# Wider PSUM rotation for spreading the batch-norm table, and a new order for the GpSimd zero fills around the inverse root

A Trainium2 kernel in raw Bass, reviewed for correctness before it was run.

## The reference

~~~python
import numpy as np
import jax
import jax.numpy as jnp
def _softmax(x, axis=-1):
    return jax.nn.softmax(x, axis=axis)
def _gelu(x):
    return jax.nn.gelu(x, approximate=True)
def _silu(x):
    return jax.nn.silu(x)
def _sigmoid(x):
    return jax.nn.sigmoid(x)
def _layernorm(x, axis=-1, eps=1e-05):
    m = jnp.mean(x, axis=axis, keepdims=True)
    v = jnp.var(x, axis=axis, keepdims=True)
    return (x - m) / jnp.sqrt(v + eps)
def _scatter_add(tgt, idx, src, axis=0):
    return tgt.at[idx].add(src)
def _segment_sum(src, seg, n):
    return jax.ops.segment_sum(src, seg, n)
kernel_name = 'mk_adj_resnorm_d2_adj_r2_7bc189'
def setup_inputs(seed: int=0):
    np.random.seed(seed)
    _w = jnp.asarray
    def _rec_inputs():
        import jax
        import jax.numpy as jnp
        _gk = jax.random.key(seed)
        x = -0.000125 + 0.9999 * jax.random.normal(jax.random.fold_in(_gk, 1), (128, 64, 512), jnp.float32)
        _w = (1.0 + jnp.arange(64, dtype=jnp.float32)) ** (-0.5)
        _w = _w / _w.mean()
        _pij = jnp.clip(0.125 * _w[:, None] * _w[None, :], 0.0, 1.0)
        _a = jax.random.uniform(jax.random.fold_in(_gk, 2), (128, 64, 64)) < _pij
        _a = jnp.logical_or(_a, jnp.swapaxes(_a, -1, -2))
        _a = jnp.logical_or(_a, jnp.eye(64, dtype=bool))
        _af = _a.astype(jnp.float32)
        _af = _af * jax.random.uniform(jax.random.fold_in(_gk, 3), (128, 64, 64), jnp.float32, 0.05, 0.999994)
        adj = _af
        return (x, adj)
    x, adj = _rec_inputs()
    def _L0_gnn_setup():
        import jax, jax.numpy as jnp
        import numpy as np
        B, N, H, E = (64, 256, 512, 4)
        BN_EPS = 1e-05
        key = jax.random.key(seed)
        ks = jax.random.split(key, 6)
        x = jax.random.normal(ks[0], (B, N, H), dtype=jnp.float32)
        adj = jax.random.uniform(ks[1], (B, N, N), dtype=jnp.float32)
        stdv = 1.0 / np.sqrt(H)
        expert_w = jax.random.uniform(ks[2], (E, H, H), minval=-stdv, maxval=stdv, dtype=jnp.float32)
        r_std = 1.0 / np.sqrt(H)
        router_w = jax.random.uniform(ks[3], (H, E), minval=-r_std, maxval=r_std, dtype=jnp.float32)
        router_b = jax.random.uniform(ks[4], (E,), minval=-r_std, maxval=r_std, dtype=jnp.float32)
        bn_gamma = jnp.ones((E, H), dtype=jnp.float32)
        bn_beta = jnp.zeros((E, H), dtype=jnp.float32)
        return {'x': x, 'adj': adj, 'router_w': router_w, 'router_b': router_b, 'expert_w': expert_w, 'bn_gamma': bn_gamma, 'bn_beta': bn_beta}
    _L0_gnn_all = _L0_gnn_setup()
    _L0_gnn_in = {k: v for k, v in _L0_gnn_all.items() if k in ('router_w', 'router_b', 'expert_w', 'bn_gamma', 'bn_beta')}
    del _L0_gnn_all
    def _L1_gnn_setup():
        import jax, jax.numpy as jnp
        import numpy as np
        NUM_HEADS = 16
        key = jax.random.key(seed)
        ks = jax.random.split(key, 7)
        B, N, D = (16, 256, 512)
        return {'x': jax.random.normal(ks[0], (B, N, D), dtype=jnp.float32), 'spatial_encoding': jax.random.normal(ks[1], (B, N, N), dtype=jnp.float32), 'edge_encoding': jax.random.normal(ks[2], (B, N, N), dtype=jnp.float32), 'Wq': jax.random.normal(ks[3], (D, D), dtype=jnp.float32) * D ** (-0.5), 'Wk': jax.random.normal(ks[4], (D, D), dtype=jnp.float32) * D ** (-0.5), 'Wv': jax.random.normal(ks[5], (D, D), dtype=jnp.float32) * D ** (-0.5), 'Wo': jax.random.normal(ks[6], (D, D), dtype=jnp.float32) * D ** (-0.5)}
    _L1_gnn_all = _L1_gnn_setup()
    _L1_gnn_in = {k: v for k, v in _L1_gnn_all.items() if k in ('Wq', 'Wk', 'Wv', 'Wo')}
    del _L1_gnn_all
    return {'x': x, 'adj': adj, 'L0_gnn_router_w': _L0_gnn_in['router_w'], 'L0_gnn_router_b': _L0_gnn_in['router_b'], 'L0_gnn_expert_w': _L0_gnn_in['expert_w'], 'L0_gnn_bn_gamma': _L0_gnn_in['bn_gamma'], 'L0_gnn_bn_beta': _L0_gnn_in['bn_beta'], 'L1_gnn_Wq': _L1_gnn_in['Wq'], 'L1_gnn_Wk': _L1_gnn_in['Wk'], 'L1_gnn_Wv': _L1_gnn_in['Wv'], 'L1_gnn_Wo': _L1_gnn_in['Wo']}
def reference(x, adj, L0_gnn_router_w, L0_gnn_router_b, L0_gnn_expert_w, L0_gnn_bn_gamma, L0_gnn_bn_beta, L1_gnn_Wq, L1_gnn_Wk, L1_gnn_Wv, L1_gnn_Wo):
    import jax
    import jax.numpy as jnp
    def _L0_gnn_ref(x, adj, router_w, router_b, expert_w, bn_gamma, bn_beta):
        import jax, jax.numpy as jnp
        import numpy as np
        B, N, H, E = (64, 256, 512, 4)
        BN_EPS = 1e-05
        scores = x.mean(axis=1) @ router_w + router_b
        top1 = jnp.argmax(scores, axis=-1)
        n_exp = expert_w.shape[0]
        W = expert_w[top1]
        support = jnp.einsum('bnh,bhk->bnk', x, W)
        out = jnp.einsum('bnm,bmk->bnk', adj, support)
        s = jax.ops.segment_sum(out.sum(axis=1), top1, num_segments=n_exp)
        ss = jax.ops.segment_sum((out * out).sum(axis=1), top1, num_segments=n_exp)
        cnt = jax.ops.segment_sum(jnp.ones_like(top1, dtype=out.dtype), top1, num_segments=n_exp) * out.shape[1]
        cnt = jnp.maximum(cnt, 1.0)[:, None]
        mean = s / cnt
        var = ss / cnt - mean * mean
        m = mean[top1][:, None, :]
        inv = jax.lax.rsqrt(var[top1][:, None, :] + BN_EPS)
        y = (out - m) * inv * bn_gamma[top1][:, None, :] + bn_beta[top1][:, None, :]
        return jax.nn.relu(y)
    def _L1_gnn_ref(x, spatial_encoding, edge_encoding, Wq, Wk, Wv, Wo):
        import jax, jax.numpy as jnp
        import numpy as np
        NUM_HEADS = 16
        B, N, D = x.shape
        H = NUM_HEADS
        hd = D // H
        scale = D ** (-0.5)
        def split_heads(t):
            return t.reshape(B, N, H, hd).transpose(0, 2, 1, 3)
        q = split_heads(x @ Wq.T)
        k = split_heads(x @ Wk.T)
        v = split_heads(x @ Wv.T)
        bias = (spatial_encoding + edge_encoding)[:, None]
        a = jnp.einsum('bhnd,bhmd->bhnm', q, k) * scale + bias
        row_nonzero = jnp.any(a != 0, axis=-1, keepdims=True)
        a = jnp.where(row_nonzero, a, -jnp.inf)
        p = jax.nn.softmax(a, axis=-1)
        p = jnp.where(jnp.isnan(p), 0.0, p)
        o = jnp.einsum('bhnm,bhmd->bhnd', p, v)
        o = o.transpose(0, 2, 1, 3).reshape(B, N, D)
        return o @ Wo.T
    x = _layernorm(x + _L0_gnn_ref(x, adj, L0_gnn_router_w, L0_gnn_router_b, L0_gnn_expert_w, L0_gnn_bn_gamma, L0_gnn_bn_beta), axis=-1)
    x = _layernorm(x + _L1_gnn_ref(x, adj, adj, L1_gnn_Wq, L1_gnn_Wk, L1_gnn_Wv, L1_gnn_Wo), axis=-1)
    return x
_drawn_inputs = setup_inputs
def setup_inputs(seed=0):
    import zlib
    import numpy as np
    out = dict(_drawn_inputs(seed))
    spreads = {'L0_gnn_bn_gamma': (1.0, 0.2), 'L0_gnn_bn_beta': (0.0, 0.1)}
    factors = {}
    for name, (base, spread) in spreads.items():
        noise = np.random.default_rng([zlib.crc32(name.encode()), seed]).standard_normal(out[name].shape)
        drawn = base * np.exp(spread * noise) if base else spread * noise
        out[name] = jnp.asarray(drawn.astype(out[name].dtype))
    for name, factor in factors.items():
        out[name] = (out[name] * factor).astype(out[name].dtype)
    return out
~~~

## The kernel before

This version passed the check below.

Parts that the change does not touch are left out, as marked.

~~~python
from contextlib import ExitStack
import numpy as np
import concourse.bass as bass
from concourse import mybir
from concourse.bass import ds
F32 = mybir.dt.float32
F32R = mybir.dt.float32r
I32 = mybir.dt.int32
ALU = mybir.AluOpType
ACT = mybir.ActivationFunctionType
AX = mybir.AxisListType
P = 128
RING1 = 4
RINGZ = 4
EPS = 1e-5
class Quad:
    def __init__(self, k, i=None, unroll=1):
        self.k, self.i, self.unroll = k, i, unroll
    def __add__(self, n):
        return Quad(self.k + n, self.i, self.unroll)
    def value(self, per_quad, extra=0):
        if self.i is None:
# ... lines 23 to 44 left out
def graph_layers(nc, x, adj, adjT, router_w, router_b, expert_w, gammaT, betaT, wqT, wkT, wvT, woT, out):
    B, N, D = x.shape
    E = expert_w.shape[0]
    H = 16
    HD = D // H
    C = D // P
    HC = P // HD
    NQ = B // 4
    SLOTS = B + E
    TILES = SLOTS // 2
    YG = C * N
    BIG = max(B + 1, P + 1) * YG
    SCALE = float(D) ** -0.5
# ... lines 58 to 62 left out
    z_dram = nc.dram_tensor("z_scratch", [B + SLOTS, N, D], F32, kind="Internal").ap()
    z_q = z_dram[0:B].rearrange("(q t g) n d -> q (g n) t d", t=2, g=2)
    outer = ExitStack()
    with outer:
        def sem(name):
            return outer.enter_context(nc.semaphore(name))
        ps = outer.enter_context(nc.psum_tensor("ps", [P, 8, 512], F32))
        def sb(stack, name, shape, dt=F32):
            return stack.enter_context(nc.sbuf_tensor(name, shape, dt))
# ... lines 72 to 78 left out
        def part(*shape):
# ... lines 80 to 84 left out
            return big[:, at:at + n].rearrange(f"p ({' '.join(names)}) -> p {' '.join(names)}", **dict(zip(names, shape)))
        tab = part(2, E, D)
        kz = [part(C, 4, HC * N) for p in range(2)]
        vz = [part(2, H // 2, 2, 2 * HD) for p in range(2)]
        zx = part(2, 2, D)
        passing = used[0]
# ... lines 91 to 95 left out
        def load_zx(sp, q):
            row = ds(q.value(1), 1)
            sp.dma_start(zx[:, 0, :, :], z_q[row].rearrange("a p t d -> (a p) t d")).then_inc(zx_loaded, 16)
            sp.dma_start(zx[:, 1, :, :], x_q[row].rearrange("a p t d -> (a p) t d")).then_inc(zx_loaded, 16)
        with ExitStack() as st:
            x_in = [big[:, (NQ - RING1 + m) * 4 * YG:(NQ - RING1 + m + 1) * 4 * YG].rearrange("p (t d) -> p t d", t=2)
                    for m in range(RING1)]
            z_sums = sb(st, "z_sums", [P, E, D])
            raw = z_sums[:, 0:2, :]
            zs = sb(st, "zs", [P, RINGZ, D])
            square = sb(st, "square", [P, D])
            early = zs[:].rearrange("p t d -> p (t d)")
            aT = early[:, 0:RING1 * 2 * (P + 2)].rearrange("p (m t n) -> p m t n", m=RING1, t=2)
            xsum = early[:, RINGZ * D - C * B:].rearrange("p (c b) -> p c b", c=C)
            assert RING1 * 2 * (P + 2) + B + SLOTS + C * B <= RINGZ * D
            yh = sb(st, "yh", [P, 2, C, P], F32R)
            yl = sb(st, "yl", [P, 2, C, P], F32R)
            rw = sb(st, "rw", [P, C, E])
            rb = sb(st, "rb", [B, E])
            gT = sb(st, "gT", [P, C, E])
            bT = sb(st, "bT", [P, C, E])
            ones = sb(st, "ones", [P, 1])
            eid = sb(st, "eid", [P, 2, E])
            slot_id_i = sb(st, "slot_id_i", [P, SLOTS], I32)
            graph_id_i = sb(st, "graph_id_i", [P, 1], I32)
            graph_id = sb(st, "graph_id", [P, 2])
            score = sb(st, "score", [B, E])
            best = sb(st, "best", [B, 1])
            hit = sb(st, "hit", [B, E])
            ecol = sb(st, "ecol", [B, 3])
            onehot = sb(st, "onehot", [B, E])
            rank = sb(st, "rank", [B, 3])
            even_i = sb(st, "even_i", [B, E], I32)
            even = sb(st, "even", [B, E])
            at = RING1 * 2 * (P + 2)
            before = early[0:B, at:at + B]
            slot_id = early[:, at + B:at + B + SLOTS]
            slot_of = early[0:B, 0:SLOTS]
            same = early[0:B, SLOTS:SLOTS + B]
            empty = early[0:1, SLOTS + B:2 * SLOTS + B]
            tile_word = sb(st, "tile_word", [1, TILES], I32)
            place = sb(st, "place", [1, SLOTS], I32)
            tile_expert = sb(st, "tile_expert", [1, TILES], I32)
            inv_count = sb(st, "inv_count", [P, 2, E])
            bn = sb(st, "bn", [P, 4, C, E])
            psY = [ps[:, 2 * m:2 * m + 2, :].rearrange("p b (c n) -> p (b c) n", c=2) for m in range(4)]
            psZ = [ps[:, t, :] for t in range(2)]
            psT1 = [ps[:, 2 + k, :].rearrange("p (c e r) -> p c e r", c=C, e=E) for k in range(2)]
            psRow = ps[:, 2, :]
            psSmall = ps[:, 3, :]
            psSum = ps[:, 4:8, :]
            w_loaded = [sem(f"w_loaded{p}") for p in range(2)]
            w_high = sem("w_high")
            w_low = sem("w_low")
            small_loaded = sem("small_loaded")
            x_loaded = [sem(f"x_loaded{m}") for m in range(RING1)]
            adj_loaded1 = [sem(f"adj_loaded1_{m}") for m in range(RING1 // 2)]
            aT_ready = sem("aT_ready")
            consts1 = sem("consts1")
            ids = sem("ids")
            y_done = sem("y_done")
            y_kept = [sem(f"y_kept{t}") for t in range(2)]
            scored = sem("scored")
            route = sem("route")
            route_pe = sem("route_pe")
            sorted_ = sem("sorted")
            yh_done = sem("yh_done")
            yl_done = sem("yl_done")
            z_done = sem("z_done")
            z_copied = sem("z_copied")
            z_squared = sem("z_squared")
            z_sums_zeroed = sem("z_sums_zeroed")
            square_sums_zeroed = sem("square_sums_zeroed")
            z_summed = sem("z_summed")
            squares_summed = sem("squares_summed")
            z_stored = [sem(f"z_stored{m}") for m in range(RINGZ)]
            zeroed = sem("zeroed")
            raw2_loaded = [sem(f"raw2_loaded{m}") for m in range(4)]
            proj_high = sem("proj_high")
            proj_low = sem("proj_low")
            sums_set = sem("sums_set")
            rows_done = sem("rows_done")
            rows_set = sem("rows_set")
            folded = sem("folded")
            bn_step = sem("bn_step")
            bn_root = sem("bn_root")
            spread = sem("spread")
            tab_set = sem("tab_set")
            NJ = TILES // 2
            w_rows = expert_w.rearrange("e (c p) d -> (e c) p d", p=P)
            wh_c, wl_c = (w.rearrange("p e c d -> p (e c) d") for w in (w_h, w_l))
            NW = E * C
            PIECES = min(NW, NQ // 2)
            assert NQ % 4 == 0
            def graph_cols(q, t):
                return big[:, ds(q.value(4 * YG, 2 * t * YG), 2 * YG)].rearrange("p (g c n) -> p c g n", g=2, c=C)
            def keep_y(eng, op, q, t):
# ... lines 193 to 195 left out
                op(graph_cols(q, t), src[:, :, 0:P].rearrange("p c (g n) -> p c g n", g=2)).then_inc(y_kept[t], 1)
            def act_copy(dst, src):
                return nc.scalar.activation(dst, src, ACT.Copy)
            def with_pieces(keep, split):
# ... lines 200 to 217 left out
            with nc.Block() as block:
                @block.sync
                def _(sp):
# ... lines 221 to 242 left out
                    sp.dma_start(rw[:], router_w.rearrange("(c p) e -> p c e", p=P)).then_inc(small_loaded, 16)
                    sp.dma_start(rb[:], router_b.rearrange("(a e) -> a e", a=1).to_broadcast([B, E])).then_inc(small_loaded, 16)
                    sp.dma_start(gT[:], gammaT.rearrange("(c p) e -> p c e", p=P)).then_inc(small_loaded, 16)
                    sp.dma_start(bT[:], betaT.rearrange("(c p) e -> p c e", p=P)).then_inc(small_loaded, 16)
# ... lines 247 to 252 left out
                    steps(sp, step, 0, 0, NQ - RING1, NQ - RING1 - 1, RING1)
                    for n in range(PIECES, NW):
                        load_weights(Quad(n))
                    sp.wait_ge(sorted_, 4)
                    def store(j):
                        for t in range(2):
                            g = [sp.value_load(place[0:1, ds(j.value(4, 2 * t + h), 1)], min_val=0, max_val=B + SLOTS - 1)
                                 for h in range(2)]
                            sp.wait_ge(z_copied, j.value(2, t + 1))
                            for h in range(2):
                                sp.dma_start(z_dram[ds(g[h], 1)].rearrange("a n d -> (a n) d"),
                                             zs[h * N:(h + 1) * N, z_slot(j, t), :]).then_inc(z_stored[z_slot(j, t)], 16)
                    steps(sp, store, 0, 3, NJ - 2, NJ - 2, 2)
                    sp.wait_ge(yl_done, 4 * NJ)
                    sp.wait_ge(yh_done, 4 * NJ)
                    for m, w in enumerate((wqT, wkT, wvT, woT)):
                        sp.dma_start(raw2[:, m, :, :], w.rearrange("(c p) d -> p c d", p=P)).then_inc(raw2_loaded[m], 16)
                    store(Quad(NJ - 1))
                    for m in range(RINGZ):
                        sp.wait_ge(z_stored[m], 32 * ((TILES - m + RINGZ - 1) // RINGZ))
                    load_zx(sp, Quad(0))
                @block.gpsimd
                def _(pool):
                    nc.gpsimd.memset(ident[:], 0.0).then_inc(ids, 1)
                    nc.gpsimd.memset(before, 0.0).then_inc(ids, 1)
                    nc.gpsimd.iota(slot_id_i[:], pattern=[[1, SLOTS]], base=0, channel_multiplier=0).then_inc(ids, 1)
                    nc.gpsimd.iota(graph_id_i[:], pattern=[[0, 1]], base=-B, channel_multiplier=1).then_inc(ids, 1)
                    pool.wait_ge(ids, 4)
                    nc.gpsimd.affine_select(out=ident[:], in_=ident[:], compare_op=ALU.not_equal, fill=1.0,
                                            base=0, pattern=[[-1, P]], channel_multiplier=1).then_inc(ids, 1)
                    nc.gpsimd.affine_select(out=before, in_=before, compare_op=ALU.is_ge, fill=1.0,
                                            base=0, pattern=[[1, B]], channel_multiplier=-1).then_inc(ids, 1)
                    nc.gpsimd.memset(minus_half[:], -0.5).then_inc(ids, 1)
                    pool.wait_ge(w_low, NW)
                    nc.gpsimd.memset(z_sums[:], 0.0).then_inc(z_sums_zeroed, 1)
                    pool.wait_ge(sorted_, 4)
                    pool.wait_ge(z_sums_zeroed, 1)
                    def add_z(j):
                        for t in range(2):
                            e = expert_of(pool, j, t)
                            pool.wait_ge(z_copied, j.value(2, t + 1))
                            if not (j.before(1) and t == 0):
                                pool.wait_ge(z_summed, j.value(2, t))
                            sums = row(z_sums, e)
                            nc.gpsimd.tensor_tensor(sums, sums, zs[:, z_slot(j, t), :], ALU.add).then_inc(z_summed, 1)
                    steps(pool, add_z, 0, 3, NJ, NJ - 1, 2)
                    pool.wait_ge(yl_done, 4 * NJ)
                    pool.wait_ge(yh_done, 4 * NJ)
                    for zeros in kz:
                        nc.gpsimd.memset(zeros, 0.0).then_inc(zeroed, 1)
                    pool.wait_ge(bn_step, 3)
                    pool.wait_ge(ids, 7)
                    nc.gpsimd.tensor_tensor(bn[:, 1, :, :], bn[:, 1, :, :],
                                            minus_half[:].rearrange("p (c e) -> p c e", c=C), ALU.pow).then_inc(bn_root, 1)
                    for zeros in vz:
                        nc.gpsimd.memset(zeros, 0.0).then_inc(zeroed, 1)
                    pool.wait_ge(zeroed, 4)
                @block.scalar
                def _(act):
                    def keep(q):
                        keep_y(act, act_copy, q, 0)
                    def high_part(n):
                        act.wait_ge(w_loaded[n.slot(2)], n.turn(2, 16, 16))
                        act_copy(row(wh_c, n.value(1)), raw[:, n.slot(2), :]).then_inc(w_high, 1)
                    steps(act, with_pieces(keep, high_part), 0, 0, NQ, NQ - 1, 4)
                    for n in range(PIECES, NW):
                        high_part(Quad(n))
                    act.wait_ge(sorted_, 4)
                    act.wait_ge(y_kept[0], 2 * NQ)
                    act.wait_ge(y_kept[1], 2 * NQ)
                    def y_high(j, t):
                        g = graphs_in(word_of(act, j, t))
                        if not j.before(1):
                            act.wait_ge(z_done, j.value(2, t - 1))
                        for h in range(2):
                            act_copy(yh[:, t, :, h * N:(h + 1) * N], y_half(g[h])).then_inc(yh_done, 1)
                    def z_out(j, t):
                        act.wait_ge(z_done, j.value(2, t + 1))
                        if not j.before(2):
                            act.wait_ge(z_stored[z_slot(j, t)], j.turn(2, 32))
                            act.wait_ge(z_summed, j.value(2, t - 3))
                        act_copy(zs[:, z_slot(j, t), :], psZ[t]).then_inc(z_copied, 1)
                        act.wait_ge(z_copied, j.value(2, t + 1))
                        if not (j.before(1) and t == 0):
                            act.wait_ge(squares_summed, j.value(2, t))
                        nc.scalar.activation(square[:], zs[:, z_slot(j, t), :], ACT.Square).then_inc(z_squared, 1)
                    def step(j):
                        for t in range(2):
                            y_high(j, t)
                            if not j.before(1):
                                z_out(j + -1, t)
                    steps(act, step, 0, 3, NJ, NJ - 1, 2)
                    for t in range(2):
                        z_out(Quad(NJ - 1), t)
                    act.wait_ge(squares_summed, TILES)
                    act_copy(square_sums[:, 0:2, :], psSum[:, 0:2, :]).then_inc(sums_set, 1)
                    def proj_high_part(m):
                        act.wait_ge(raw2_loaded[m], 16)
                        act_copy(w_h[:, m, :, :], raw2[:, m, :, :]).then_inc(proj_high, 1)
                    act.wait_ge(z_done, TILES)
                    act.wait_ge(rows_done, 1)
                    act_copy(rows[:, 0, :], ps[:, 0, :]).then_inc(rows_set, 1)
                    for m in range(4):
                        proj_high_part(m)
                    for k in range(2):
                        for e in range(E):
                            act.wait_ge(spread, k * E + e + 1)
                            act_copy(tab[:, k, e, :], ps[:, 4 + (k * E + e) % 4, :]).then_inc(tab_set, 1)
                @block.vector
                def _(dve):
                    nc.vector.memset(aT, 0.0).then_inc(consts1, 1)
                    dve.wait_ge(consts1, 1)
                    for g in range(2):
                        ins = nc.vector.memset(aT[g * N:(g + 1) * N, :, :, P + g:P + g + 1], 1.0)
                    ins.then_inc(aT_ready, 1)
                    nc.vector.memset(ones[:], 1.0)
                    for e in range(E):
                        nc.vector.memset(eid[:, 0, e:e + 1], float(e - E))
                        nc.vector.memset(eid[:, 1, e:e + 1], float(e))
                    nc.vector.memset(big[:, B * YG:(B + 1) * YG], 0.0).then_inc(consts1, 1)
                    def expert_low_part(n):
                        dve.wait_ge(w_high, n.value(1, 1))
                        nc.vector.tensor_tensor(row(wl_c, n.value(1)), raw[:, n.slot(2), :], row(wh_c, n.value(1)),
                                                ALU.subtract).then_inc(w_low, 1)
                    keep = with_pieces(lambda q: keep_y(dve, nc.vector.tensor_copy, q, 1), expert_low_part)
                    steps(dve, keep, 0, 0, NQ, NQ - 1, 4)
                    for n in range(PIECES, NW):
                        expert_low_part(Quad(n))
                    chain = [0]
                    def link(ins):
                        chain[0] += 1
                        ins.then_inc(route, 1)
                        dve.wait_ge(route, chain[0])
                    dve.wait_ge(ids, 7)
                    dve.wait_ge(consts1, 2)
                    dve.wait_ge(small_loaded, 64)
                    nc.vector.tensor_copy(slot_id, slot_id_i[:])
                    nc.vector.tensor_copy(graph_id[:, 0:1], graph_id_i[:])
                    nc.vector.tensor_scalar(graph_id[:, 1:2], graph_id_i[:], 256.0, None, ALU.mult)
                    dve.wait_ge(scored, 1)
                    link(nc.vector.scalar_tensor_tensor(out=score[:], in0=psSmall[0:B, 0:E], scalar=1.0 / N, in1=rb[:],
                                                        op0=ALU.mult, op1=ALU.add))
                    link(nc.vector.tensor_reduce(best[:], score[:], AX.X, ALU.max))
                    link(nc.vector.scalar_tensor_tensor(out=hit[:], in0=score[:], scalar=best[:, 0:1], in1=eid[0:B, 0, :],
                                                        op0=ALU.is_ge, op1=ALU.mult))
                    link(nc.vector.tensor_reduce(ecol[:, 0:1], hit[:], AX.X, ALU.min))
                    nc.vector.tensor_scalar(ecol[:, 1:2], ecol[:, 0:1], float(E), None, ALU.add)
                    nc.vector.tensor_scalar(ecol[:, 2:3], ecol[:, 0:1], float(E), 65536.0, ALU.add, ALU.mult)
                    link(nc.vector.tensor_scalar(onehot[:], eid[0:B, 0, :], ecol[:, 0:1], None, ALU.is_equal))
                    for t in range(2):
                        dve.wait_ge(y_kept[t], 2 * NQ)
                    nc.vector.memset(psSum[:, 0:2, :], 0.0).then_inc(square_sums_zeroed, 1)
                    dve.wait_ge(route_pe, 1)
                    nc.vector.tensor_copy(expert[:], psRow[0:1, 0:B]).then_inc(sorted_, 1)
                    link(nc.vector.scalar_tensor_tensor(out=same, in0=psRow[0:B, 0:B], scalar=ecol[:, 1:2], in1=before,
                                                        op0=ALU.is_equal, op1=ALU.mult))
# ... lines 409 to 463 left out
                    dve.wait_ge(rows_done, 2)
                    nc.vector.tensor_copy(rows[:, 1, :], ps[:, 1, :]).then_inc(rows_set, 1)
                    dve.wait_ge(folded, 1)
                    by_expert = inv_count[:, 1, :].unsqueeze(1).to_broadcast([P, C, E])
                    nc.vector.tensor_tensor(bn[:, 0, :, :], psT1[0][:, :, :, 0], by_expert, ALU.mult)
                    bn_link(nc.vector.tensor_tensor(bn[:, 1, :, :], psT1[1][:, :, :, 0], by_expert, ALU.mult))
                    bn_link(nc.vector.tensor_tensor(bn[:, 2, :, :], bn[:, 0, :, :], bn[:, 0, :, :], ALU.mult))
                    flat = [bn[:, i, :, :].rearrange("p c e -> p (c e)") for i in range(4)]
                    bn_link(nc.vector.scalar_tensor_tensor(out=flat[1], in0=flat[1], scalar=EPS, in1=flat[2],
                                                           op0=ALU.add, op1=ALU.subtract))
                    low_part(0)
                    dve.wait_ge(bn_root, 1)
                    bn_link(nc.vector.tensor_tensor(bn[:, 2, :, :], bn[:, 1, :, :], gT[:], ALU.mult))
                    bn_link(nc.vector.tensor_tensor(bn[:, 0, :, :], bn[:, 0, :, :], bn[:, 2, :, :], ALU.mult))
                    bn_link(nc.vector.tensor_tensor(bn[:, 3, :, :], bT[:], bn[:, 0, :, :], ALU.subtract))
                    for m in range(1, 4):
                        low_part(m)
                @block.tensor
                def _(pe):
# ... lines 483 to 503 left out
                    pe.wait_ge(route, 5)
                    pe.matmul(psRow[:, 0:B], ecol[:, 1:2].to_broadcast([B, P]), ident[0:B, 0:B], start=True, stop=True,
                              skip_group_check=True)
                    pe.matmul(psRow[:, B:B + E], ones[0:B, :].to_broadcast([B, P]), onehot[:], start=True, stop=True,
                              skip_group_check=True).then_inc(route_pe, 1)
                    pe.wait_ge(route, 14)
                    pe.matmul(psSmall[0:1, 0:SLOTS], graph_id[0:B, 0:1], slot_of, start=True, stop=True, skip_group_check=True)
                    pe.matmul(psSmall[0:1, SLOTS:SLOTS + TILES], ecol[:, 1:2], slot_of[:, 0:SLOTS:2], start=True, stop=True,
                              skip_group_check=True)
                    words = SLOTS + TILES
                    pe.matmul(psSmall[0:1, words:words + TILES], graph_id[0:B, 0:1], slot_of[:, 0:SLOTS:2],
                              start=True, stop=False, skip_group_check=True)
                    pe.matmul(psSmall[0:1, words:words + TILES], graph_id[0:B, 1:2], slot_of[:, 1:SLOTS:2],
                              start=False, stop=False, skip_group_check=True)
                    pe.matmul(psSmall[0:1, words + 2:words + TILES], ecol[:, 2:3], slot_of[:, 0:SLOTS - 4:2],
                              start=False, stop=True, skip_group_check=True).then_inc(route_pe, 1)
                    pe.wait_ge(sorted_, 4)
                    pe.wait_ge(w_low, NW)
                    def products(j, t):
                        e = expert_of(pe, j, t)
                        pe.wait_ge(yl_done, j.value(4, 2 * t + 2))
                        if not j.before(1):
                            pe.wait_ge(z_copied, j.value(2, t - 1))
                        n = 0
                        for ya, wa in ((yh, w_h), (yh, w_l), (yl, w_h)):
                            for c in range(C):
                                ins = pe.matmul(psZ[t], ya[:, t, c, :], wa[:, ds(e, 1), c, :].rearrange("p a d -> p (a d)"),
                                                start=(n == 0), stop=(n == 3 * C - 1))
                                n += 1
                        ins.then_inc(z_done, 1)
                    def step(j):
                        products(j, 0)
                        products(j, 1)
                    steps(pe, step, 0, 1, NJ, NJ - 1, 4)
                    pe.wait_ge(z_copied, TILES)
                    for k, sums in enumerate((z_sums, square_sums)):
                        if k == 0:
                            pe.wait_ge(z_summed, TILES)
                        else:
                            pe.wait_ge(sums_set, 2)
                        for e in range(E):
                            part_e = slice(e * (P // E), (e + 1) * (P // E))
                            ins = pe.matmul(ps[part_e, k, :], ones[:].to_broadcast([P, P // E]), sums[:, e, :],
                                            start=True, stop=True, skip_group_check=True)
                        ins.then_inc(rows_done, 1)
                    pe.wait_ge(rows_set, 2)
                    for c in range(C):
                        for k in range(2):
                            ins = pe.transpose(psT1[k][:, c, :, :].rearrange("p e r -> p (e r)"), rows[:, k, c * P:(c + 1) * P],
                                               ident[:])
                    ins.then_inc(folded, 1)
                    for k in range(2):
                        pe.wait_ge(bn_step, 4 if k == 0 else 6)
                        for e in range(E):
                            n = k * E + e
                            if n >= 4:
                                pe.wait_ge(tab_set, n - 3)
                            for c in range(C):
                                ins = pe.matmul(ps[:, 4 + n % 4, c * P:(c + 1) * P], bn[:, 2 + k, c, e:e + 1].to_broadcast([P, P]),
                                                ident[:], start=True, stop=True, skip_group_check=True)
                            ins.then_inc(spread, 1)
        with ExitStack() as st:
            x1 = part(4, 2, D)
            qT = [part(C, 2 * P) for p in range(2)]
            sc = part(2, H, N)
            pT = part(H // 2, P)
            o = part(2, D)
            res = part(2, D)
            adj_in = part(2, N)
            adj2 = part(2, N)
            mx = part(2, H)
            amx = part(2, H)
            tot = part(2, H)
            inv = part(2, H)
            waiter = part(2)
            st1, st2 = part(2, 6), part(2, 6)
            ag1, ag2 = part(2, 2), part(2, 2)
            ve1, ve2 = part(2), part(2)
            rs1, rs2 = part(2), part(2)
            xTh = sb(st, "xTh", [P, C, 2 * P], F32R)
            xTl = sb(st, "xTl", [P, C, 2 * P], F32R)
            oTh = sb(st, "oTh", [P, 2, C, P], F32R)
            oTl = sb(st, "oTl", [P, 2, C, P], F32R)
            RING_XT, RING_Q, RING_K, RING_V, RING_OT, RING_O = (1, 2), (3, 4, 5, 6), (7, 8, 9, 10), (11, 13), (12, 15), (14, 0)
            def ring(use):
                return ps[:, use % 4, :]
            psS = ps[:, 4:6, :].rearrange("p b n -> p (b n)")
            psT = ps[:, 6:8, :].rearrange("p b (k n) -> p (b k) n", n=P)
            psO = ps[:, 4:6, :].rearrange("p b (k g n) -> p (b k) g n", g=2, n=2 * HD)
            zeros2 = sem("zeros2")
            adj_loaded = sem("adj_loaded")
            out_stored = [sem(f"out_stored{t}") for t in range(2)]
            xT_done = sem("xT_done")
            q_done = sem("q_done")
            k_done = sem("k_done")
            v_done = sem("v_done")
            s_done = sem("s_done")
            pT_done = sem("pT_done")
            pv_done = sem("pv_done")
            oT_done = sem("oT_done")
            o_done = sem("o_done")
            xTh_done = sem("xTh_done")
            q_set = sem("q_set")
            k_set = sem("k_set")
            v_set = sem("v_set")
            exp_done = sem("exp_done")
            pT_set = sem("pT_set")
# ... lines 611 to 638 left out
            def first_batch_norm(eng, ops, graphs, steps_done):
                todo = [(k, *graph) for graph in graphs for k in range(2)]
                for n, (k, t, g, e) in enumerate(todo):
# ... lines 642 to 644 left out
                    zt = zx[half, 0, t, :]
                    ins = ops.tensor_tensor(zt, zt, tab[half, k, ds(e, 1), :].rearrange("p a d -> p (a d)"),
                                            (ALU.mult, ALU.add)[k])
                    ins.then_inc(*((steps_done, 1) if n + 1 < len(todo) else (bn_applied, len(todo))))
# ... lines 649 to 652 left out
            with nc.Block() as block:
                @block.sync
                def _(sp):
# ... lines 656 to 673 left out
                    for t in range(2):
                        sp.wait_ge(out_stored[t], 16 * NQ)
                @block.gpsimd
                def _(pool):
                    def shift(q, t):
# ... lines 679 to 681 left out
                        pool.wait_ge(absmax_done, q.value(2, t + 1))
                        nc.gpsimd.tensor_tensor(sc[:, t, :, :], sc[:, t, :, :],
                                                mx[:, t, :].unsqueeze(2).to_broadcast([P, H, N]),
                                                ALU.subtract).then_inc(shifted, 1)
                    def batch_norm(q, t):
                        e = experts(pool, q, t)
                        pool.wait_ge(zx_loaded, q.value(32, 32))
                        if q.before(1):
                            first_batch_norm(pool, nc.gpsimd, [(0, g, e[g]) for g in range(2)], bn_first[0])
                            return
                        if t == 1 and not q.before(2):
                            pool.wait_ge(shifted, (q + -2).value(2, 1))
                        for k, op in enumerate((ALU.mult, ALU.add)):
                            for g in range(2):
                                rows = slice(g * N, (g + 1) * N)
                                zt = zx[rows, 0, t, :]
                                if k or g:
                                    pool.wait_ge(bn_applied, q.value(8, 4 * t + 2 * k + g))
                                nc.gpsimd.tensor_tensor(zt, zt, tab[rows, k, ds(e[g], 1), :].rearrange("p a d -> p (a d)"),
                                                        op).then_inc(bn_applied, 1)
                    def root(q, t):
                        pool.wait_ge(var2, q.value(2, t + 1))
                        nc.gpsimd.tensor_tensor(rs2[:, t:t + 1], ve2[:, t:t + 1], minus_half[:, 0:1], ALU.pow).then_inc(root2, 1)
                    def body(a, b, c, d):
                        if a is not None:
# ... lines 707 to 721 left out
                        if a is not None:
                            pool.wait_ge(var1, a.value(1, 1))
                            nc.gpsimd.tensor_tensor(rs1, ve1, minus_half[:, 0:2], ALU.pow).then_inc(root1, 1)
                        if c is not None:
                            root(c, 0)
                    pipeline(pool, body)
                @block.scalar
                def _(act):
# ... lines 730 to 740 left out
                    def k_out(b, c_):
                        act.wait_ge(k_done, b.value(C, c_ + 1))
                        for j in range(HC):
                            rows = slice(j * HD, (j + 1) * HD)
                            ins = nc.scalar.activation(kz[b.slot(2)][rows, c_, :, j * N:(j + 1) * N],
                                                       ring(RING_K[c_])[rows, 0:2 * P].rearrange("p (g n) -> p g n", g=4), ACT.Copy)
                        ins.then_inc(k_set, 1)
                    def v_out(b, t):
# ... lines 749 to 751 left out
                        for g in range(2):
                            for j in range(2):
                                src = ring(RING_V[t])[g * N:(g + 1) * N, :].rearrange("p (k j d) -> p k j d", j=2, d=HD)[:, :, j, :]
                                ins = nc.scalar.activation(
                                    vz[b.slot(2)][j * N:(j + 1) * N, t, :, g, j * HD:(j + 1) * HD], src, ACT.Copy)
                        ins.then_inc(v_set, 1)
                    def exponential(c, t):
# ... lines 759 to 798 left out
                def _(dve):
# ... lines 800 to 832 left out
                    def add_bias(c, t):
# ... lines 834 to 839 left out
                        nc.vector.scalar_tensor_tensor(out=sc[:, t, :, :], in0=psS.rearrange("p (h m) -> p h m", m=N), scalar=SCALE,
                                                       in1=adj2[:, t, :].unsqueeze(1).to_broadcast([P, H, N]),
                                                       op0=ALU.mult, op1=ALU.add).then_inc(biased, 1)
                    def maxima(c, t):
# ... lines 844 to 862 left out
                    def normalise(c, t):
# ... lines 864 to 867 left out
                        for g in range(2):
                            rows = slice(g * N, (g + 1) * N)
                            nc.vector.tensor_tensor(
                                o[rows, t, :].rearrange("p (k j d) -> p k j d", j=2, d=HD),
                                psO[rows, :, g, :].rearrange("p k (j d) -> p k j d", d=HD),
                                inv[rows, t, :].rearrange("p (k j) -> p k j", j=2).unsqueeze(3).to_broadcast([N, H // 2, 2, HD]),
                                ALU.mult).then_inc(o_normed, 1)
                    def o_transposed_low(c, t):
# ... lines 876 to 929 left out
                def _(pe):
# ... lines 931 to 949 left out
                    def scores(c, t):
# ... lines 951 to 958 left out
                        for c_ in range(C):
                            for g in range(2):
                                rows = slice(g * N, (g + 1) * N)
                                ins = pe.matmul(psS[rows, c_ * HC * N:(c_ + 1) * HC * N],
                                                qT[p][:, c_, t * P + g * N:t * P + (g + 1) * N], kz[p][:, c_, 2 * t + g, :],
                                                start=True, stop=True, skip_group_check=True)
                        ins.then_inc(s_done, 1)
# ... lines 966 to 982 left out
                    def attend(c, t):
# ... lines 984 to 989 left out
                        for k in range(H // 2):
                            ins = pe.matmul(psO[:, k, :, :].rearrange("p g n -> p (g n)"), pT[:, k, :],
                                            vz[c.slot(2)][:, t, k, :, :].rearrange("p g n -> p (g n)"), start=True, stop=True)
                        ins.then_inc(pv_done, 1)
                    def o_transposes(c, t, last):
# ... lines 995 to 1046 left out
_IN = ["x", "adj", "adjT", "router_w", "router_b", "expert_w", "gammaT", "betaT", "wqT", "wkT", "wvT", "woT"]
def kernel(x, adj, L0_gnn_router_w, L0_gnn_router_b, L0_gnn_expert_w, L0_gnn_bn_gamma, L0_gnn_bn_beta,
# ... lines 1049 to 1059 left out
    for name in _IN:
        a = np.ascontiguousarray(laid_out[name])
        arrays[f"in_{name}"] = a
        args.append(nc.dram_tensor(f"in_{name}", a.shape, mybir.dt.from_np(a.dtype), kind="ExternalInput").ap())
    args.append(nc.dram_tensor("out_0", x.shape, F32, kind="ExternalOutput").ap())
# ... lines 1065 to 1068 left out
~~~

## The change

The end of the first phase broadcasts eight rows of batch-norm scale and shift over all partitions through PSUM, and ScalarE copies them into `tab`. The change gives these products six banks instead of four by adding banks 0 and 1, which are idle once the sum rows have been read, so TensorE can run further ahead of ScalarE. GpSimd now clears only `kz[0]` before the inverse root that the batch-norm chain needs. It clears `kz[1]` and both `vz` buffers afterwards, so the root is not held up by a fill that nobody is waiting for.

~~~diff
--- before.py
+++ after.py
@@ -140,8 +140,9 @@
             bn = sb(st, "bn", [P, 4, C, E])
             psY = [ps[:, 2 * m:2 * m + 2, :].rearrange("p b (c n) -> p (b c) n", c=2) for m in range(4)]
             psZ = [ps[:, t, :] for t in range(2)]
             psT1 = [ps[:, 2 + k, :].rearrange("p (c e r) -> p c e r", c=C, e=E) for k in range(2)]
+            psTab = [ps[:, bank, :] for bank in (4, 5, 6, 7, 0, 1)]
             psRow = ps[:, 2, :]
             psSmall = ps[:, 3, :]
             psSum = ps[:, 4:8, :]
             w_loaded = [sem(f"w_loaded{p}") for p in range(2)]
@@ -297,15 +298,14 @@
                             nc.gpsimd.tensor_tensor(sums, sums, zs[:, z_slot(j, t), :], ALU.add).then_inc(z_summed, 1)
                     steps(pool, add_z, 0, 3, NJ, NJ - 1, 2)
                     pool.wait_ge(yl_done, 4 * NJ)
                     pool.wait_ge(yh_done, 4 * NJ)
-                    for zeros in kz:
-                        nc.gpsimd.memset(zeros, 0.0).then_inc(zeroed, 1)
+                    nc.gpsimd.memset(kz[0], 0.0).then_inc(zeroed, 1)
                     pool.wait_ge(bn_step, 3)
                     pool.wait_ge(ids, 7)
                     nc.gpsimd.tensor_tensor(bn[:, 1, :, :], bn[:, 1, :, :],
                                             minus_half[:].rearrange("p (c e) -> p c e", c=C), ALU.pow).then_inc(bn_root, 1)
-                    for zeros in vz:
+                    for zeros in (kz[1], *vz):
                         nc.gpsimd.memset(zeros, 0.0).then_inc(zeroed, 1)
                     pool.wait_ge(zeroed, 4)
                 @block.scalar
                 def _(act):
@@ -356,9 +356,9 @@
                         proj_high_part(m)
                     for k in range(2):
                         for e in range(E):
                             act.wait_ge(spread, k * E + e + 1)
-                            act_copy(tab[:, k, e, :], ps[:, 4 + (k * E + e) % 4, :]).then_inc(tab_set, 1)
+                            act_copy(tab[:, k, e, :], psTab[(k * E + e) % 6]).then_inc(tab_set, 1)
                 @block.vector
                 def _(dve):
                     nc.vector.memset(aT, 0.0).then_inc(consts1, 1)
                     dve.wait_ge(consts1, 1)
@@ -555,12 +555,12 @@
                     for k in range(2):
                         pe.wait_ge(bn_step, 4 if k == 0 else 6)
                         for e in range(E):
                             n = k * E + e
-                            if n >= 4:
-                                pe.wait_ge(tab_set, n - 3)
+                            if n >= 6:
+                                pe.wait_ge(tab_set, n - 5)
                             for c in range(C):
-                                ins = pe.matmul(ps[:, 4 + n % 4, c * P:(c + 1) * P], bn[:, 2 + k, c, e:e + 1].to_broadcast([P, P]),
+                                ins = pe.matmul(psTab[n % 6][:, c * P:(c + 1) * P], bn[:, 2 + k, c, e:e + 1].to_broadcast([P, P]),
                                                 ident[:], start=True, stop=True, skip_group_check=True)
                             ins.then_inc(spread, 1)
         with ExitStack() as st:
             x1 = part(4, 2, D)
~~~

## The check

The check is the build for the chip, then a run in the instruction-level simulator with its race detector on. The run must end, and the outputs must be finite and agree with the reference within bounds. The ways it can end:

A. it passes
B. a data race: two accesses to the same memory (SBUF, PSUM or DRAM) that nothing orders, a PSUM bank conflict among them
C. a semaphore race: a wait that different increments can meet, or an increment or clear that is not ordered with a wait and can change what the wait sees
D. deadlock or hang: instructions wait on each other for ever, whether the build finds the cycle, the simulator stops, or the run times out
E. NaN or inf turns up in an output or on the way
F. wrong values: finite, but they differ from the reference by more than the check allows
G. a read of memory that was never written or still holds another tile's data, or an access out of bounds
H. the build refuses the kernel: no space, an operand or instruction that the hardware rules do not allow, or a check of the builder such as low-precision accumulation
I. the chip stops the program with an error

## The review, before the run

**Banks 0 and 1, newly in the rotation.** Their latest earlier users are `psZ[0]` and `psZ[1]`, then the sum rows written to `ps[part_e, k, :]`. The `psZ` reads are closed by `pe.wait_ge(z_copied, TILES)`. The rows are read by ScalarE (`act_copy(rows[:, 0, :], ps[:, 0, :])`) and by VectorE (`tensor_copy(rows[:, 1, :], ps[:, 1, :])`). Each read adds one to `rows_set`. TensorE passes `pe.wait_ge(rows_set, 2)` before the transposes, hence before any spread product. Two increments exist and both are needed, so both reads are finished when n = 4 writes bank 0 and n = 5 writes bank 1.

**Banks 4 to 7.** They held `psSum`. Both halves are copied out before `pe.wait_ge(sums_set, 2)`, which precedes the second sum row. This is unchanged.

**Banks 2 and 3.** `psT1` lives there and VectorE reads it. `psTab` lists (4, 5, 6, 7, 0, 1), so no spread product touches them.

**Rotation counts.** n = 0..5 go to banks 4, 5, 6, 7, 0, 1; n = 6 returns to bank 4 and n = 7 to bank 5. Bank 4 is free after copy 0, when `tab_set` is 1, and n = 6 waits for 6 - 5 = 1. Bank 5 is free after copy 1, and n = 7 waits for 2. The reader uses `psTab[(k * E + e) % 6]`, the same index as the writer, and waits for `spread` at n + 1. Writer and reader are in different banks whenever they overlap, as the Trainium skill's page "PSUM — Partial Sum Buffer" requires.

**Deadlock.** TensorE first blocks on `tab_set` at n = 6. ScalarE needs only `spread` at 1 for copy 0, and that increment is already issued. The earlier ScalarE waits on `raw2_loaded` do not depend on the spread. `bn_step` reaches 4 and 6 as before; the pow still waits for 3.

**Accumulation bits and coverage.** Each product is a lone `start=True, stop=True` matmul. Four blocks of 128 columns fill all 512, so a later block clearing the bank's bits loses no data and ScalarE reads only written columns.

**Lost implication.** TensorE formerly ended block one having seen `tab_set` at 4, and now at 2. ScalarE issues every `proj_high_part` before the first `tab` copy, so a value of 1 already follows all of them.

**Zero fills.** `kz[0]` plus `(kz[1], *vz)` makes four increments against `pool.wait_ge(zeroed, 4)`. With D = 512 and N = 64, `tab` occupies `big` floats 0 to 4095, the two `kz` follow to 12287, the two `vz` to 16383 and `zx` to 18431. The late `kz[1]` fill therefore misses the ScalarE writes to `tab` and the DMA into `zx`. All fills still follow the full `yl_done` and `yh_done` waits, so the kept y data in `big` is dead. The views `raw2`, `rows` and `square_sums` are defined in omitted lines. The old `kz[1]` fill was not ordered against their writers, so an overlap would already have raced.

**Phase boundary, the place of least trust.** ScalarE's last reads now include bank 1 (n = 5). In the second block `RING_XT = (1, 2)` makes bank 1 an early TensorE target. ScalarE does not wait on its own last copies. Two things order this. The second phase reuses SBUF of the closed `st`, and the passing version depended on the block boundary for that. Also, the x transposes take data computed from `tab`, so whatever orders the `tab` reads after the copies puts these writes after them too.

**Shapes and numerics.** `psTab[n % 6][:, c * P:(c + 1) * P]` is the same [128, 128] slice as before. Operands, dtypes and order of arithmetic do not change.

A 93%, B 3%, C 0.5%, D 1%, E 0.3%, F 1%, G 0.5%, H 0.5%, I 0.2%

Forecast: A

## The result

The version passed the check.

## Which parts matter

Each of these was run through the same check:

- the change without its part at lines 301 to 302 (from `for zeros in kz:`) of the kernel before: failed with a data race ("RaceCondition: Single-core race (core 0) / WRITE(big) without proper synchronization with prior op WRITE(big) which is Pool instruction #81, but this WRITE is only synchronized with Pool instructions through #79. / Prior Instruction I-879 :  PL Memset out=[dt.float32@big_set+8192:[[33024, 128], [1, 4096]]] mode=Const constant=0  update:S[zeroed]++1")
- the change without its part at lines 360 to 360 (from `act_copy(tab[:, k, e, :], ps[:, 4 + (k * E + e) % 4, :]).then_inc(tab_`) of the kernel before: failed with a data race ("PsumBankConflict: PSUM bank conflict (core 0): Activation READ(ps) and the earlier PE WRITE(ps) both use PSUM bank 4, partitions 0-31, and nothing orders them: the earlier instruction is PE instruction #1103 and engine Activation is only synchronized with PE instructions through #1095. Two engines may not access one 2048-byte PSUM bank within the same 32-partition quadrant at the same time, reads included and whether or not their bytes overlap (here partitions 0-127 on PE and 0-127 on Activation): the bank is one single-ported RAM per partition and the h")
- the change without its part at lines 559 to 562 (from `if n >= 4:`) of the kernel before: gave wrong values ("output 0 (128, 64, 512): relative error 9.390e-01 (under 2e-2 is asked for); farthest at (77, 2, 422): -2.2351064682006836 for 5.866868019104004")

## Why

The riskiest place is the rotation over `psTab`, whose banks are 4, 5, 6, 7, 0 and 1. TensorE writes `psTab[n % 6]` and ScalarE reads `psTab[(k * E + e) % 6]`, where k * E + e is the same n. Product n adds one to `spread`, and ScalarE waits for `k * E + e + 1` before the copy. Only n = 6 and n = 7 use a bank a second time. They wait for `tab_set` at 1 and 2, so copies 0 and 1 have left banks 4 and 5.

Writer and reader must use the same list, and two of the runs show this from both sides.

- **Reader left at `4 + (k * E + e) % 4`.** The run failed with a bank conflict on bank 4. Copy n = 4 then reads bank 4 once `spread` is 5, while TensorE writes n = 6 into bank 4 once `tab_set` is 1, and nothing orders the two. The message fits: #1103 is eight instructions past #1095, which is two products of four matmuls.
- **Writer left at `4 + n % 4`, with its old wait.** The run gave finite wrong values. Copies n = 4 and 5 read banks 0 and 1, where the sum rows still stand. Copies n = 6 and 7 read banks 4 and 5, which hold products 4 and 5. All four shift rows in `tab[:, 1, ...]` are therefore wrong. Every access remains ordered, which explains why the failure is one of values and not a race.

Banks 0 and 1 are free in time because `pe.wait_ge(rows_set, 2)` stands before the transposes and so before every product. ScalarE's copy of `ps[:, 0, :]` and VectorE's copy of `ps[:, 1, :]` each give one of the two increments. A wait for 1 would not show that both copies are finished (not run). A wait of `n - 6` in the rotation would let n = 6 start on bank 4 before copy 0 (not run).

The zero fills hold because each of the four buffers is filled exactly once. `kz[0]` is filled first and `(kz[1], *vz)` after the root, which makes the four increments that `pool.wait_ge(zeroed, 4)` asks for.

The run with the old loop kept and the new tail in place filled `kz[1]` twice. The detector named the earlier fill at float 8192 of `big`, 4096 long. That is `kz[1]`: `tab` takes floats 0 to 4095 and `kz[0]` takes 4096 to 8191. The waits that stood between the two GpSimd writes, on `bn_step` and `ids`, do not cover the earlier fill, and program order on one engine did not count as ordering, even though both write zeros. That version would also have made five increments on `zeroed` with a wait for only four, but the race came first.

Moving the `kz[1]` fill is safe against `tab`, `vz` and `zx` because `part` gives them separate ranges. It still follows the full `yl_done` and `yh_done` waits.

The evidence does not settle everything. No run removes the `rows_set` wait or tests the hand-over to the second phase, where TensorE uses bank 1 again; only the pass speaks for them. No timing is shown, so whether six banks or the earlier root save time is open.

## On a chip

No run on a chip is shown. The Trainium skill's "PSUM — Partial Sum Buffer" says that two engines in one bank and quadrant at once raise `PSUM_COLLISION`, so the chip relies on the same `spread`, `tab_set` and `rows_set` waits that the simulator checked. Whether the wider rotation gains any time there rests on nothing shown.

## The review in hindsight

The forecast was right. The deciding step was the rotation count: "n = 6 returns to bank 4 and n = 7 to bank 5", with waits for 1 and 2, together with the remark that the reader uses "the same index as the writer". The two runs that changed only one side of this pair failed, one with a bank conflict and one with wrong values.

The review also closed banks 0 and 1 by counting both increments of `rows_set`, and it placed the `kz` buffers in `big` by float offset. The tool message later confirmed the offset of `kz[1]`.

One point was thinner than it could have been. The review counted four fills against `zeroed`, but did not say that a second fill of a buffer would need a wait that covers the first, because the check did not take program order between GpSimd writes as ordering. The run with `kz[1]` filled twice failed on exactly that.

Its least trusted place, the phase boundary, rested partly on an argument from the earlier passing version. The pass agrees with it, but no run isolates it.

## What to carry to other kernels

When a PSUM rotation changes length, change the writer's index, the reader's index and the reuse wait together, and list the bank for each trip on both sides. A mismatch may appear as a bank conflict, or as ordered reads of the wrong bank that only the values betray. When a fill is moved, check that the old one is gone: two GpSimd writes to the same bytes, with no wait between them that covers the first, were reported as a race here, even though both write zero.
